# A change to a kernel

A Trainium2 kernel in raw Bass. Each change is traced through the code before it is run; then its result is given, and at the end why.

## The inputs

The reference program's inputs, by name, type and shape:

~~~text
x: float32 [64, 64, 1024]
cond_512: float32 [64, 128]
L0_cond_weights: float32 [4, 64, 64, 3]
L0_cond_biases: float32 [4, 64]
L0_cond_mod_w: float32 [4, 64, 128]
L0_cond_mod_b: float32 [4, 64]
L1_cond_weights: float32 [4, 64, 64, 3]
L1_cond_biases: float32 [4, 64]
L1_cond_mod_w: float32 [4, 64, 128]
L1_cond_mod_b: float32 [4, 64]
L2_cond_weights: float32 [4, 64, 64, 3]
L2_cond_biases: float32 [4, 64]
L2_cond_mod_w: float32 [4, 64, 128]
L2_cond_mod_b: float32 [4, 64]
L3_cond_weights: float32 [4, 64, 64, 3]
L3_cond_biases: float32 [4, 64]
L3_cond_mod_w: float32 [4, 64, 128]
L3_cond_mod_b: float32 [4, 64]
~~~

## The kernel

This version passes the check below. Parts that the changes do not touch are left out, as marked.

~~~python
from contextlib import ExitStack
import numpy as np
import concourse.bass as bass
from concourse import mybir
F32 = mybir.dt.float32
F32R = mybir.dt.float32r
ALU = mybir.AluOpType
ACT = mybir.ActivationFunctionType
IDENT = ACT.Identity
NB, C, L, SD = 64, 64, 1024, 128
NBLK, NLAY, K = 4, 4, 3
NL = NBLK * NLAY
SCALE = 1.0 / float(np.sqrt(C * K ** 2))
EPS = 1e-8
M = L // 2
XW = M + 1
ZPAD = 2
GS = 8
NG = NB // GS
NR = 3
QS = 4
STEPS = [(2 * (p // (2 * NBLK)) + p % 2, (p // 2) % NBLK) for p in range(NG * NBLK)]
NS = len(STEPS)
NN = NS * GS
# ... lines 25 to 36 stand in the diff
ZP, OP, VG, EP = 0, 2, 4, 6
def blur_table():
    t = np.zeros((2 * C, NJ * K), np.float32)
    for half in range(2):
        for j in range(NJ):
            for c in range(K):
                i = 2 * j - 8 - half + 4 + c
# ... lines 44 to 50 stand in the diff
            return ctx.enter_context(nc.sbuf_tensor(name, shape, dt))
# ... lines 52 to 59 stand in the diff
        w0h = sb("w0h", [128, NBLK, 4, C], F32R)
        w0l = sb("w0l", [128, NBLK, 4, C], F32R)
        w2h = sb("w2h", [128, NBLK, 4, C], F32R)
# ... lines 63 to 70 left out
        tab = {n: sb(f"t_{n}", [128, NBLK, NB]) for n in names}
        Bk = sb("Bk", [128, NBLK + 1, NB])
# ... lines 73 to 82 left out
        vl = sb("vl", [128, 2, QS, C], F32R)
# ... lines 84 to 99 stand in the diff
        wsq = xcols(0, LC * K)[0:C].rearrange("p (l t c) -> p l t c", l=NLAY, t=K)
        wsum = wsq[:, :, 0, :]
        ssq = xcols(LC * K, LC)[0:C].rearrange("p (l b) -> p l b", l=NLAY)
# ... lines 103 to 117 stand in the diff
            "Sp", "sq", "Dp", "var", "rcp", "sqrt",
# ... lines 119 to 131 stand in the diff
        def where(n):
            st, i = divmod(n, GS)
            g, k = STEPS[st]
            return st, k, g * GS + i, (g % NR) * GS + i
# ... lines 136 to 145 left out
        def applied(st):
            return sum(1 for p in range(st + 1) if STEPS[p][1] < NBLK - 1)
# ... lines 148 to 150 left out
        def g_at(n):
            q, i = divmod(n + G_LEAD, QS)
# ... lines 153 to 166 stand in the diff
        def _(sp):
            def load(b):
                p, use = pair_of(b)
                if use > 1:
# ... lines 171 to 177 stand in the diff
                p, use = pair_of(b)
# ... lines 179 to 195 stand in the diff
        @block.tensor
        def _(pe):
            fl = ps[:, EP:EP + 2, :].rearrange("p k n -> p (k n)")
            def twice(at, n, a, b, first=True, last=True):
                for h in range(2):
                    m = pe.matmul(fl[h * C:(h + 1) * C, at:at + n], a, b, start=first, stop=last, skip_group_check=True)
                return m
# ... lines 203 to 210 stand in the diff
                elif stage == DEMOD:
                    pe.wait_ge(s["sq"], k + 1)
# ... lines 213 to 215 left out
                elif stage == BIAS_U:
                    pe.wait_ge(s["bv1"], k + 1)
# ... lines 218 to 220 left out
                    if k >= 1:
                        for t in range(K):
                            m = twice(NB, NB, wT[:, k, LT[0], t, :], bv[:, 2, :], t == 0, t == K - 1)
                    m.then_inc(s["bp1"], 1)
# ... lines 225 to 231 stand in the diff
            pe.wait_ge(s["c_small"], 16)
# ... lines 233 to 242 left out
            def conv0(n):
                k, b = where(n)[1], n % 2
                pe.wait_ge(s["xlo"], n + 1)
                if n % GS == 0:
                    pe.wait_ge(s["wl"], k + 1)
# ... lines 248 to 254 left out
            def convg(n):
# ... lines 256 to 260 left out
                if n >= 2:
                    pe.wait_ge(s["xnew"], n - 1)
# ... lines 263 to 267 left out
            def v_products(q):
                k = STEPS[q * QS // GS][1]
                pe.wait_ge(s["w3l"], q + 1)
                pe.wait_ge(s["wl"], k + 1)
# ... lines 272 to 280 left out
            def g_products(q):
                k = STEPS[q * QS // GS][1]
                pe.wait_ge(s["vl"], q + 1)
                pe.wait_ge(s["rt"], k + 1)
                seen = set()
                for jw in range(NJ - 1):
                    for sg in range(4):
                        for o in range(3):
# ... lines 289 to 291 left out
                            bank, at = VG + sr // 2, (sr % 2) * QS * C
# ... lines 293 to 297 left out
                            else:
                                m = stacked(ps[:, bank, at:at + QS * C],
                                            rd[:, k, jw - 1:jw + 1, :], rdl[:, k, jw - 1:jw + 1, :],
# ... lines 301 to 343 stand in the diff
                    conv0(max(n + 1, 0))
# ... lines 345 to 356 left out
                if v_at(n) is not None:
# ... lines 358 to 370 stand in the diff
                elif stage == DEMOD:
# ... lines 372 to 376 left out
            def xhi(n):
                st, k, b, sl = where(n)
                act.wait_ge(s["bv1"], k + 1)
# ... lines 380 to 382 left out
                else:
                    act.wait_ge(s["xnew"], n - 2 * GS + 1)
                    act.wait_ge(s["eap"], applied(st - 2))
# ... lines 386 to 389 left out
            def zhi(n):
                st, k, b, sl = where(n)
                act.wait_ge(s["conv0"], n + 1)
                act.wait_ge(s["tabs"], k + 1)
                if n >= 2:
                    act.wait_ge(s["convg"], n - 1)
                act.activation(zh[n % 2][:, ZPAD:ZPAD + M], ps[:, ZP + n % 2, :], IDENT,
                               bias=tab["bx"][:, k, b:b + 1]).then_inc(s["zhi"], 1)
# ... lines 398 to 404 stand in the diff
                if q >= 1:
                    act.wait_ge(s["V"], q)
                act.activation(w3h[:, :, :, :], w3q[:, :, :, :], ACT.Copy).then_inc(s["w3h"], 1)
            def vhi(q):
# ... lines 409 to 411 left out
                act.activation(vh[:, :, :, :], vf[:, :, :, :], ACT.Copy).then_inc(s["vh"], 1)
            def ghi(h):
# ... lines 414 to 416 left out
                src, dst = gp[:, 2 * (h % 2):2 * (h % 2) + 2, :, :], gh[h % 3]
                act.activation(dst[:, :, 0:8:2, :], src, ACT.Copy).then_inc(s["gh"], 1)
                act.activation(dst[C:128, :, 1:8:2, :], src[0:C], ACT.Copy)
                act.activation(dst[0:C, :, 1:6:2, :], src[C:128, :, 1:4, :], ACT.Copy).then_inc(s["ghs"], 1)
# ... lines 421 to 439 left out
        def _(dve):
            chain = [0]
            def link(ins):
                chain[0] += 1
                ins.then_inc(s["dve_set"], 1)
                dve.wait_ge(s["dve_set"], chain[0])
# ... lines 446 to 448 left out
            def setup(k, stage):
                T = {n: t[:, k, :] for n, t in tab.items()}
                mb, bi = vec[:, 4 * k:4 * k + 4], [vec[:, NL + 4 * k + l:NL + 4 * k + l + 1] for l in range(NLAY)]
                def ch(a):
                    return a.broadcast_to([128, NB])
                if stage == SQUARES:
                    dve.wait_ge(s_taps[k], 16)
                    dve.wait_ge(s_pack[k], 16)
# ... lines 457 to 460 left out
                elif stage == STYLE:
                    dve.wait_ge(s["Sp"], k + 1)
                    link(dve.tensor_tensor(sall, fl[:, 0:4 * NB].rearrange("p (l b) -> p l b", l=NLAY), bc(mb, NB), ALU.add))
                    dve.tensor_tensor(ssq, sall[0:C], sall[0:C], ALU.mult).then_inc(s["sq"], 1)
                elif stage == DEMOD:
                    dve.wait_ge(s["Dp"], k + 1)
                    dve.tensor_scalar(var, fl[:, 512:512 + 4 * NB].rearrange("p (l b) -> p l b", l=NLAY),
                                      SCALE * SCALE, EPS, ALU.mult, ALU.add).then_inc(s["var"], 1)
                    dve.wait_ge(s["var"], k + 1)
                    dve.reciprocal(tmp, var).then_inc(s["rcp"], 1)
# ... lines 471 to 476 left out
                elif stage == TABLES:
                    dve.scalar_tensor_tensor(tmp[:, 0, :], var[:, 0, :], 1.0 / (SCALE * SCALE), dall[:, 0, :],
                                             ALU.mult, ALU.mult)
                    dve.tensor_copy(T["S0"], sall[:, 0, :])
                    dve.tensor_tensor(T["T1"], dall[:, 0, :], dall[:, 1, :], ALU.mult)
# ... lines 482 to 495 stand in the diff
                    link(dve.tensor_tensor(rf[min(t, 1)], w, bc(coef.rearrange("p (j t) -> p j t", t=K)[:, :, t], C),
# ... lines 497 to 499 left out
                elif stage == SPLIT_W:
# ... lines 501 to 504 left out
                    dve.tensor_tensor(w0l[:, k], w0f[:, k], w0h[:, k].bitcast(F32), ALU.subtract).then_inc(s["wl"], 1)
                elif stage == SPLIT_R:
# ... lines 507 to 511 left out
                    dve.tensor_tensor(rl[:, k, :, :], rf[0], rh[:, k, :, :].bitcast(F32),
                                      ALU.subtract).then_inc(s["rt"], 1)
                elif stage == BIAS_U:
# ... lines 515 to 517 left out
                    link(dve.tensor_tensor(bv[:, 1, :], fl[0:C, 0:NB], T["E2"][0:C], ALU.mult))
                    dve.tensor_tensor(bv[:, 1, :], bv[:, 1, :], T["sbb"][0:C], ALU.add).then_inc(s["bv2"], 1)
                elif stage == BIAS_S:
                    dve.wait_ge(s["bp2"], k + 1)
                    link(dve.tensor_tensor(T["c3"], fl[:, 512:512 + NB], T["D3"], ALU.mult))
                    link(dve.tensor_tensor(beta, T["c3"], ch(bi[3]), ALU.add))
                    link(dve.tensor_scalar(T["c3"], T["c3"], -1.0, None, ALU.mult))
                    dve.tensor_tensor(Bk[:, k + 1, :], Bk[:, k, :], beta, ALU.add).then_inc(s["tabs"], 1)
# ... lines 526 to 530 left out
            def xlo(n):
                st, k, b, sl = where(n)
                dve.wait_ge(s["xhi"], n + 1)
                dve.scalar_tensor_tensor(xl[n % 2][:, 0:XW], X[:, sl, :], tab["S0"][:, k, b:b + 1],
                                         xh[n % 2][:, 0:XW].bitcast(F32), ALU.mult, ALU.subtract).then_inc(s["xlo"], 1)
# ... lines 536 to 540 left out
                    .then_inc(s["zlo"], 1)
# ... lines 542 to 548 stand in the diff
                                         ALU.mult, ALU.add).then_inc(s["xnew"], 1)
            def vfull(q):
# ... lines 551 to 556 left out
                dve.tensor_tensor(vf[:, :, :, :], pv, e, ALU.mult).then_inc(s["vf"], 1)
            def vlo(q):
                dve.wait_ge(s["vh"], q + 1)
                hi = vh[:, :, :, :].bitcast(F32)
                dve.tensor_tensor(vh[C:128, 2], vf[0:C, 2], hi[0:C, 2], ALU.subtract)
                dve.tensor_tensor(vl[:, :, :, :], vf[:, 0:2], hi[:, 0:2], ALU.subtract).then_inc(s["vl"], 1)
            def gscale(q):
# ... lines 564 to 569 left out
                dve.tensor_tensor(gp[:, :, :, :], pg, t1, ALU.mult).then_inc(s["gp"], 1)
            def glo(h):
                dve.wait_ge(s["gh"], h + 1)
                dst = gl[h % 3]
                dve.tensor_tensor(dst[:, :, 0:8:2, :], gp[:, 2 * (h % 2):2 * (h % 2) + 2, :, :],
                                  gh[h % 3][:, :, 0:8:2, :].bitcast(F32), ALU.subtract).then_inc(s["glr"], 1)
# ... lines 576 to 612 stand in the diff
                if n >= 1:
# ... lines 614 to 617 left out
                    vlo(v_at(n - 1))
# ... lines 619 to 625 stand in the diff
                for half in range(2):
                    if g_at(n - 1 - half) is not None:
# ... lines 628 to 635 stand in the diff
            counts, open_ = {}, {}
            def sig(ins, name="chp", by=1):
                ins.then_inc(s[name], by)
                counts[name] = open_[name] = counts.get(name, 0) + by
            def fence():
                for name, n in open_.items():
                    pool.wait_ge(s[name], n)
                open_.clear()
# ... lines 644 to 651 stand in the diff
                link(pool.memset(a[0:C, :, 7, :].bitcast(F32), 0.0))
            sig(pool.memset(en[:, :, :, :], 0.0), "z0")
            def w3s(q):
                st, k, b, sl = where(q * QS)
                pool.wait_ge(s["bv1"], k + 1)
                pool.wait_ge(s["w3in"], 16)
# ... lines 658 to 662 left out
            def w3lo(q):
                pool.wait_ge(s["w3h"], q + 1)
                fence()
# ... lines 666 to 756 stand in the diff
                sig(pool.tensor_copy(xv[0:C, :, 1:M + 1:M - 1], ev[0:C]))
                sig(pool.tensor_scalar(xv[0:C, :, 0], Bk[0:C, k + 1, b:b + GS], -1.0, None, ALU.mult), "eap")
                fence()
# ... lines 760 to 766 stand in the diff
                fence()
            w3s(0)
# ... lines 769 to 792 stand in the diff
    nc = bacc.Bacc("TRN2", target_bir_lowering=False, num_devices=1)
    arrays = {}
    def dram(name, a):
        a = np.ascontiguousarray(a)
        arrays[name] = a
        return nc.dram_tensor(name, a.shape, mybir.dt.from_np(a.dtype), kind="ExternalInput").ap()
    x = np.asarray(inputs["x"])
    xin = np.zeros((NB, 128, XW), np.float32)
# ... lines 801 to 819 stand in the diff
            p2[r, h:h + K] = w[2].transpose(0, 2, 1)
# ... lines 821 to 823 left out
            small[r, NB + NL + NLAY * k:NB + NL + NLAY * (k + 1)] = bias.T
# ... lines 825 to 838 stand in the diff
# ... lines 839 to 841 left out
~~~

## The check

Each version is built for the chip and then run in the instruction-level simulator with its race detector on. The run must end, and the outputs must be finite and agree with the reference within bounds. A version can fail by a data race, a semaphore race, a deadlock, NaN or inf, wrong values, a read of memory that it has not written, or a refusal by the build. The simulator fills memory that was never written with NaN and refuses most reads of bytes that still belong to an earlier tile.

## Change 1, to the kernel above

~~~diff
--- before.py
+++ after.py
@@ -25,12 +25,17 @@
 NQ = NN // QS
 V_LEAD, G_LEAD = 6, 4
 EDGE_SLOTS = (3, 4, 6, 7)
+PS = 2 * GS
+BUILD_SLOTS, SETS_SLOT = (11, 14), 15
 SQUARES, STYLE, DEMOD, NEWTON, TABLES, BIAS_U, BIAS_S, SPLIT_W, R_TAP0, R_TAP1, R_TAP2, SPLIT_R = range(12)
 SETUP_SLOTS = {0: (SQUARES,), 1: (STYLE,), 2: (DEMOD,), 3: (NEWTON,), 4: (TABLES,), 5: (BIAS_U, R_TAP0),
                6: (SPLIT_W, R_TAP1), 7: (R_TAP2,), 9: (BIAS_S,), 10: (SPLIT_R,)}
-PACK = NLAY * C + K * C + 4 * C + 4 * C
-TAPS = 3 * K * C + K * C
-SMALL = NB + 2 * NL + 7 * K
+OFF_MW, OFF_W1T, OFF_W2, OFF_WT, OFF_W1N, OFF_W0 = 0, 256, 448, 704, 1280, 1472
+PACK = OFF_WT
+WALL = OFF_W0 + 4 * C
+YT, OT, ST = 0, 8 * C, 17 * C
+NSET = 6 * C
+SMALL = NB + 2 * NL + 7 * K + 2 * 8 * K
 LT = {0: 0, 2: 1, 3: 2}
 NJ = 7
 ALLBLUR = [1, 6, 15, 20, 15, 6, 1]
@@ -44,7 +49,24 @@
                 if -6 <= 2 * j - 8 - half <= 2 and 0 <= i < 7:
                     t[half * C:(half + 1) * C, j * K + c] = ALLBLUR[i] / 32.0
     return t
-def build(nc, x, pack, taps, w3in, small, out):
+def edge_tables():
+    up, down = (0.25, 0.75, 0.75, 0.25), (0.125, 0.375, 0.375, 0.125)
+    y = np.zeros((2, 8, K), np.float32)
+    o = np.zeros((2, 8, K), np.float32)
+    for half in range(2):
+        for tile in range(4):
+            i = tile - 1 if half == 0 else tile
+            for odd in range(2):
+                for t in range(K):
+                    if 0 <= i < 3:
+                        u = 2 * i - 2 + t - odd + 1
+                        if 0 <= u < 4:
+                            y[half, 2 * tile + odd, t] = up[u]
+                    e = 2 * (tile - 1) + half if odd == 0 else 2 * tile + half
+                    if 0 <= e < 6 and 0 <= e - t < 4:
+                        o[half, 2 * tile + odd, t] = down[e - t]
+    return np.concatenate([np.repeat(a.reshape(2, 8 * K), C, axis=0) for a in (y, o)], axis=1)
+def build(nc, x, pack, taps, w3in, small, sets, out):
     ctx = ExitStack()
     with ctx:
         def sb(name, shape, dt=F32):
@@ -52,8 +74,7 @@
         def sem(name):
             return ctx.enter_context(nc.semaphore(name))
         ps = ctx.enter_context(nc.psum_tensor("ps", [128, 8, 512], F32))
-        pk = sb("pk", [128, NBLK, PACK])
-        tp = sb("tp", [C, NBLK, TAPS])
+        pk = sb("pk", [128, NBLK, WALL])
         w3f = sb("w3f", [128, NBLK, 2, C])
         misc = sb("misc", [128, SMALL])
         beta = sb("beta", [128, NB])[:, :]
@@ -84,16 +105,14 @@
         gp = sb("gp", [128, QS, 4, C])
         gh = [sb(f"gh{i}", [128, QS // 2, 8, C], F32R) for i in range(3)]
         gl = [sb(f"gl{i}", [128, QS // 2, 8, C], F32R) for i in range(3)]
-        xe = sb("xe", [C, GS, 2, 7])
-        ze = sb("ze", [C, GS, 2, 7])
-        ue = sb("ue", [C, GS, 2, 13])
-        b1 = sb("b1", [C, GS, 2, 9])
-        b2 = sb("b2", [C, GS, 2, 8])
-        ye = sb("ye", [C, GS, 2, 8])
-        se = sb("se", [C, GS, 2, 8])
-        ve = sb("ve", [C, GS, 2, 5])
-        oe = sb("oe", [128, GS, 2, 2])
-        en = sb("en", [128, 2, GS, 2])
+        xe = sb("xe", [128, PS, 8])
+        ze = sb("ze", [128, PS, 8])
+        ye = sb("ye", [128, PS, 10])
+        se = sb("se", [128, PS, 8])
+        xo = sb("xo", [128, PS, 2])
+        uq = sb("uq", [128, PS])
+        oe = sb("oe", [128, PS, 2])
+        en = sb("en", [128, 2, PS, 2])
         def xcols(lo, n):
             return X[:, 2 * GS:3 * GS, :].rearrange("p s m -> p (s m)")[:, lo:lo + n]
         LC = NLAY * C
@@ -103,15 +122,21 @@
         sall, dall, var, tmp = (xcols(LC * K + (1 + i) * LC, LC).rearrange("p (l b) -> p l b", l=NLAY) for i in range(4))
         bv = xcols(LC * (K + 5), 3 * NB)[0:C].rearrange("p (i b) -> p i b", i=3)
         rf = [xcols(LC * (K + 6) + i * NJ * C, NJ * C).rearrange("p (j c) -> p j c", j=NJ) for i in range(2)]
+        etmp = xcols(LC * (K + 6) + 2 * NJ * C, 8 * C).rearrange("p (j c) -> p j c", j=8)
         styleT = misc[:, 0:NB]
         vec = misc[:, NB:NB + 2 * NL]
-        coef = misc[:, NB + 2 * NL:SMALL]
-        mwT = pk[:, :, 0:LC].rearrange("p k (l c) -> p k l c", l=NLAY)
-        w1T = pk[:, :, LC:LC + K * C].rearrange("p k (t c) -> p k t c", t=K)
-        w2f = pk[:, :, LC + K * C:LC + K * C + 4 * C].rearrange("p k (j c) -> p k j c", j=4)
-        w0f = pk[:, :, LC + K * C + 4 * C:PACK].rearrange("p k (j c) -> p k j c", j=4)
-        wT = tp[:, :, 0:3 * K * C].rearrange("p k (l t c) -> p k l t c", l=3, t=K)
-        w1nat = tp[:, :, 3 * K * C:TAPS]
+        coef = misc[:, NB + 2 * NL:NB + 2 * NL + 7 * K]
+        ecoef = misc[:, NB + 2 * NL + 7 * K:SMALL].rearrange("p (i j t) -> p i j t", i=2, t=K)
+        mwT = pk[:, :, OFF_MW:OFF_W1T].rearrange("p k (l c) -> p k l c", l=NLAY)
+        w1T = pk[:, :, OFF_W1T:OFF_W2].rearrange("p k (t c) -> p k t c", t=K)
+        w2f = pk[:, :, OFF_W2:OFF_WT].rearrange("p k (j c) -> p k j c", j=4)
+        wT2 = pk[:, :, OFF_WT:OFF_W1N].rearrange("p k (l t c) -> p k l t c", l=3, t=K)
+        wT = wT2[0:C]
+        w1n = pk[:, :, OFF_W1N:OFF_W0].rearrange("p k (t c) -> p k t c", t=K)
+        w0f = pk[:, :, OFF_W0:WALL].rearrange("p k (j c) -> p k j c", j=4)
+        yt = pk[:, :, YT:YT + 8 * C].rearrange("p k (j c) -> p k j c", j=8)
+        ot = pk[:, :, OT:OT + 8 * C].rearrange("p k (j c) -> p k j c", j=8)
+        st_ = pk[:, :, ST:ST + NSET].rearrange("p k (j c) -> p k j c", j=6)
         s = {n: sem(f"s_{n}") for n in [
             "c_small", "w3in",
             "wh", "wl", "rt",
@@ -119,13 +144,14 @@
             "bv1", "bp1", "bv2", "bp2", "tabs",
             "z0",
             "xhi", "xlo", "conv0", "zhi", "zlo", "convg", "xnew",
-            "xb", "oed",
+            "xb", "oed", "et",
             "w3q", "w3h", "w3l", "V", "vf", "vh", "vl", "G", "gp", "gh", "ghs", "glr", "gl",
-            "xe", "zE", "zv", "ze", "uE", "uv", "ye", "sE", "sv", "ve", "oE", "ov", "en",
+            "xg", "zE", "zv", "ze", "yE", "yv", "ye", "sE", "sv", "se", "oE", "ov", "en",
             "eap",
             "dve_set", "chp"]}
         s_pack = [sem(f"s_pack{k}") for k in range(NBLK)]
         s_taps = [sem(f"s_taps{k}") for k in range(NBLK)]
+        s_sets = [sem(f"s_sets{k}") for k in range(NBLK)]
         NP = NR * GS // 2
         s_in = [sem(f"s_in{i}") for i in range(NP)]
         s_out = [sem(f"s_out{i}") for i in range(NP)]
@@ -153,14 +179,32 @@
             return q if i == 0 and 0 <= q < NQ else None
         def edge_at(n):
             st, i = divmod(n, GS)
-            if -4 <= n < 0:
-                return 0, n + 4
-            return (st + 1, EDGE_SLOTS.index(i)) if n >= 0 and i in EDGE_SLOTS and st + 1 < NS else (None, None)
+            return (st // 2, EDGE_SLOTS.index(i)) if n >= 0 and st % 2 == 0 and i in EDGE_SLOTS else (None, None)
+        def finished_at(n):
+            st, i = divmod(n, GS)
+            if n < 0:
+                return []
+            done = []
+            if st >= 1 and (st - 1) % 2 == 0 and STEPS[st - 1][1] == NBLK - 1 and i < 4:
+                done += [(st - 1) * GS + 2 * i, (st - 1) * GS + 2 * i + 1]
+            for j in range(GS):
+                s2 = (n - max(j + 2, 4)) // GS
+                if (n - max(j + 2, 4)) % GS == 0 and 0 <= s2 < NS and s2 % 2 == 1 and STEPS[s2][1] == NBLK - 1:
+                    done.append(s2 * GS + j)
+            return done
         def setup_at(n):
             if n < -4:
                 return 0, ((BIAS_U,) if n == FIRST else (BIAS_S,))
             k, i = n // (2 * GS) + 1, n % (2 * GS)
             return (k, SETUP_SLOTS.get(i, ())) if 0 <= n and k < NBLK else (None, ())
+        def build_at(n):
+            if n == -1:
+                return 0, (0, 1)
+            k, i = n // PS + 1, n % PS
+            return (k, (BUILD_SLOTS.index(i),)) if n >= 0 and k < NBLK and i in BUILD_SLOTS else (None, ())
+        def sets_at(n):
+            k, i = (0, 0) if n == 0 else (n // PS + 1, n % PS - SETS_SLOT)
+            return k if i == 0 and k < NBLK else None
         FIRST = -V_LEAD
         block = ctx.enter_context(nc.Block())
         @block.sync
@@ -171,7 +215,7 @@
                     sp.wait_ge(s_out[p], 32 * (use - 1))
                 elif b >= 2 * GS:
                     sp.wait_ge(s["tabs"], NBLK)
-                    sp.wait_ge(s["rt"], NBLK)
+                    sp.wait_ge(s["et"], NBLK)
                 sl = b % (NR * GS)
                 sp.dma_start(X[:, sl:sl + 2, :], x[b:b + 2].rearrange("b p m -> p b m")).then_inc(s_in[p], 16)
             def store(b):
@@ -179,17 +223,21 @@
                 sp.wait_ge(s["oed"], b + 1)
                 sp.dma_start(out[b], X[:, b % (NR * GS), :]).then_inc(s_out[p], 16)
             sp.dma_start(misc[:, :], small).then_inc(s["c_small"], 16)
-            sp.dma_start(tp[:, 0, :], taps[0]).then_inc(s_taps[0], 16)
+            sp.dma_start(pk[:, 0, PACK:WALL], taps[0]).then_inc(s_taps[0], 16)
             for b in range(0, 2 * GS, 2):
                 load(b)
             for k in range(1, NBLK):
-                sp.dma_start(pk[:, k, :], pack[k]).then_inc(s_pack[k], 16)
-                sp.dma_start(tp[:, k, :], taps[k]).then_inc(s_taps[k], 16)
+                sp.dma_start(pk[:, k, 0:PACK], pack[k]).then_inc(s_pack[k], 16)
+                sp.dma_start(pk[:, k, PACK:WALL], taps[k]).then_inc(s_taps[k], 16)
             for n in range(NN + 2):
+                if n < NN and sets_at(n) is not None:
+                    k = sets_at(n)
+                    sp.wait_ge(s["et"], k + 1)
+                    sp.dma_start(pk[:, k, ST:ST + NSET], sets[k]).then_inc(s_sets[k], 16)
+                for m in finished_at(n):
+                    store(where(m)[2])
                 if n < NN and loads_at(n) is not None:
                     load(loads_at(n))
-                if n >= 2 and where(n - 2)[1] == NBLK - 1:
-                    store(where(n - 2)[2])
             for b in range(NB - NR * GS, NB, 2):
                 p, use = pair_of(b)
                 sp.wait_ge(s_out[p], 32 * use)
@@ -203,8 +251,8 @@
             def setup(k, stage):
                 if stage == STYLE:
                     pe.wait_ge(s_pack[k], 16)
-                    if k >= 1:
-                        pe.wait_ge(s["ov"], 2 * k - 1)
+                    if k >= 2:
+                        pe.wait_ge(s["ov"], k - 1)
                     for l in range(NLAY):
                         m = twice(l * NB, NB, mwT[:, k, l, :], styleT)
                     m.then_inc(s["Sp"], 1)
@@ -225,7 +273,7 @@
                 elif stage == BIAS_S:
                     pe.wait_ge(s["bv2"], k + 1)
                     if k >= 1:
-                        pe.wait_ge(s["ov"], 2 * k)
+                        pe.wait_ge(s["ov"], k)
                     for t in range(K):
                         m = twice(512, NB, wT[:, k, LT[3], t, :], bv[:, 1, :], t == 0, t == K - 1)
                     m.then_inc(s["bp2"], 1)
@@ -301,43 +349,45 @@
                                             vh[:, 2, :, :], first, False)
                             seen.add(bank)
                 m.then_inc(s["G"], 1)
-            def edge(st, stage):
-                k = STEPS[st][1]
-                bank = EP + stage % 2
-                started = min(NBLK, (st - 1) // 2 + 2)
-                if stage < 3:
-                    pe.wait_ge(s[("sq", "tabs" if st % 2 == 0 else "var", "bv2")[stage]], started)
-                base = ps[0:C, bank, :]
+            def edge(p, stage):
+                k = STEPS[2 * p][1]
+                started = min(NBLK, p + 2)
                 if stage == 0:
-                    pe.wait_ge(s["xe"], st + 1)
-                    o = base[:, 0:GS * 10].rearrange("p (s e t) -> p s e t", s=GS, e=2)
-                    for t in range(K):
-                        m = pe.matmul(o, wT[:, k, LT[0], t, :], xe[:, :, :, t:t + 5], start=(t == 0), stop=(t == K - 1),
+                    pe.wait_ge(s["xg"], 2 * p + 2)
+                    pe.wait_ge(s["sq"], started)
+                    o = ps[:, EP, 0:PS * 6].rearrange("p (s e c) -> p s e c", s=PS, e=2)
+                    xv = xe[:, :, :].rearrange("p s (e c) -> p s e c", e=2)
+                    for d in range(2):
+                        m = pe.matmul(o, w0f[:, k, 2 * d:2 * d + 2, :], xv[:, :, :, d:d + 3], start=(d == 0), stop=(d == 1),
                                       skip_group_check=True)
                     m.then_inc(s["zE"], 1)
                 elif stage == 1:
-                    pe.wait_ge(s["ze"], st + 1)
-                    even = base[:, 0:GS * 12].rearrange("p (s e t) -> p s e t", s=GS, e=2)
-                    odd = base[:, GS * 12:GS * 22].rearrange("p (s e t) -> p s e t", s=GS, e=2)
-                    w1 = w1nat[:, k, :].rearrange("p (i t) -> p i t", t=K)
-                    pe.matmul(even, w1[:, :, 0], ze[:, :, :, 1:7], start=True, stop=False, skip_group_check=True)
-                    pe.matmul(even, w1[:, :, 2], ze[:, :, :, 0:6], start=False, stop=True, skip_group_check=True)
-                    pe.matmul(odd, w1[:, :, 1], ze[:, :, :, 1:6], start=False, stop=True,
-                              skip_group_check=True).then_inc(s["uE"], 1)
+                    pe.wait_ge(s["ze"], p + 1)
+                    pe.wait_ge(s["var"], started)
+                    pe.wait_ge(s["et"], k + 1)
+                    zv = ze[:, :, :].rearrange("p s (e c) -> p s e c", e=2)
+                    for tile, ab, at in ((0, 0, 0), (2, 0, 1), (1, 1, 1), (3, 1, 2)):
+                        o = ps[:, EP + 1, ab * PS * 4:(ab + 1) * PS * 4].rearrange("p (s e c) -> p s e c", s=PS, e=2)
+                        m = pe.matmul(o, yt[:, k, 2 * tile:2 * tile + 2, :], zv[:, :, :, at:at + 2], start=(tile < 2),
+                                      stop=(tile >= 2), skip_group_check=True)
+                    m.then_inc(s["yE"], 1)
                 elif stage == 2:
-                    pe.wait_ge(s["ye"], st + 1)
-                    o = base[:, 0:GS * 12].rearrange("p (s e t) -> p s e t", s=GS, e=2)
-                    for t in range(K):
-                        m = pe.matmul(o, wT[:, k, LT[2], t, :], ye[:, :, :, t:t + 6], start=(t == 0),
-                                      stop=(t == K - 1), skip_group_check=True)
+                    pe.wait_ge(s["ye"], p + 1)
+                    pe.wait_ge(s["bv2"], started)
+                    pe.wait_ge(s_sets[k], 16)
+                    o = ps[:, EP, 0:PS * 6].rearrange("p (s e c) -> p s e c", s=PS, e=2)
+                    yv = ye[:, :, :].rearrange("p s (e c) -> p s e c", e=2)
+                    for d in range(K):
+                        m = pe.matmul(o, st_[:, k, 2 * d:2 * d + 2, :], yv[:, :, :, d:d + 3], start=(d == 0),
+                                      stop=(d == K - 1), skip_group_check=True)
                     m.then_inc(s["sE"], 1)
                 else:
-                    pe.wait_ge(s["ve"], st + 1)
-                    for h in range(2):
-                        o = ps[h * C:(h + 1) * C, bank, 0:GS * 4].rearrange("p (s e t) -> p s e t", s=GS, e=2)
-                        for t in range(K):
-                            m = pe.matmul(o, wT[:, k, LT[3], t, :], ve[:, :, :, t:t + 3:2], start=(t == 0),
-                                          stop=(t == K - 1), skip_group_check=True)
+                    pe.wait_ge(s["se"], p + 1)
+                    o = ps[:, EP + 1, 0:PS * 2].rearrange("p (s e) -> p s e", s=PS)
+                    sv_ = se[:, :, :].rearrange("p s (e c) -> p s e c", e=2)
+                    for tile in range(4):
+                        m = pe.matmul(o, ot[:, k, 2 * tile:2 * tile + 2, :], sv_[:, :, :, tile], start=(tile == 0),
+                                      stop=(tile == 3), skip_group_check=True)
                     m.then_inc(s["oE"], 1)
             for n in range(FIRST, NN):
                 if 0 < n + 1 < NN or n == -2:
@@ -358,13 +408,14 @@
                     v_products(v_at(n))
         @block.scalar
         def _(act):
-            act.dma_start(pk[:, 0, :], pack[0]).then_inc(s_pack[0], 16)
+            act.dma_start(pk[:, 0, 0:PACK], pack[0]).then_inc(s_pack[0], 16)
             act.dma_start(w3f[:, :, :, :].rearrange("p k j c -> p (k j c)"), w3in).then_inc(s["w3in"], 16)
             def setup(k, stage):
                 if stage == SQUARES:
                     act.wait_ge(s_pack[k], 16)
+                    act.activation(w2h[:, k], w2f[:, k], ACT.Copy)
+                    act.wait_ge(s_taps[k], 16)
                     act.activation(w0h[:, k], w0f[:, k], ACT.Copy)
-                    act.activation(w2h[:, k], w2f[:, k], ACT.Copy)
                     for h in range(2):
                         ins = act.activation(w2d[h * C:(h + 1) * C, k], w2f[0:C, k], ACT.Copy)
                     ins.then_inc(s["wh"], 1)
@@ -398,7 +449,7 @@
             def xb(n):
                 st, k, b, sl = where(n)
                 act.wait_ge(s["xlo"], n + 1)
-                act.wait_ge(s["en"], st + 1)
+                act.wait_ge(s["xg"], st + 1)
                 act.activation(X[:, sl, :], X[:, sl, :], IDENT, bias=Bk[:, NBLK, b:b + 1]).then_inc(s["xb"], 1)
             def w3hi(q):
                 act.wait_ge(s["w3q"], q + 1)
@@ -482,14 +533,14 @@
                     dve.tensor_tensor(T["E1"], sall[:, 2, :], sall[:, 1, :], ALU.mult)
                     dve.tensor_tensor(T["E2"], sall[:, 3, :], dall[:, 2, :], ALU.mult)
                     dve.tensor_copy(T["D3"], dall[:, 3, :])
-                    dve.tensor_tensor(T["ub"], sall[:, 2, :], ch(bi[1]), ALU.mult)
+                    dve.scalar_tensor_tensor(T["ub"], sall[:, 2, :], 2.0, ch(bi[1]), ALU.mult, ALU.mult)
                     link(dve.tensor_tensor(T["sbb"], sall[:, 3, :], ch(bi[2]), ALU.mult))
                     link(dve.tensor_tensor(T["bz"], tmp[:, 0, :], ch(bi[0]), ALU.mult))
                     if k >= 1:
                         dve.tensor_tensor(bv[:, 2, :], sall[0:C, 0, :], Bk[0:C, k, :], ALU.mult)
                     else:
                         dve.tensor_copy(T["bx"], T["bz"])
-                    dve.tensor_scalar(bv[:, 0, :], T["ub"][0:C], 2.0, None, ALU.mult).then_inc(s["bv1"], 1)
+                    dve.tensor_copy(bv[:, 0, :], T["ub"][0:C]).then_inc(s["bv1"], 1)
                 elif stage in (R_TAP0, R_TAP1, R_TAP2):
                     t = stage - R_TAP0
                     w = w1T[:, k, t, :].unsqueeze(1).broadcast_to([128, NJ, C])
@@ -542,7 +593,7 @@
             def xnew(n):
                 st, k, b, sl = where(n)
                 dve.wait_ge(s["convg"], n + 1)
-                dve.wait_ge(s["en"], st + 1)
+                dve.wait_ge(s["xg"], st + 1)
                 if k == NBLK - 1:
                     dve.wait_ge(s["xb"], b + 1)
                 dve.scalar_tensor_tensor(X[:, sl, 1:M], ps[:, OP + n % 2, 1:M], tab["D3"][:, k, b:b + 1], X[:, sl, 1:M],
@@ -576,37 +627,31 @@
                 dve.wait_ge(s["glr"], h + 1)
                 dve.tensor_copy(dst[C:128, :, 1:8:2, :], dst[0:C, :, 0:8:2, :].bitcast(F32))
                 dve.tensor_copy(dst[0:C, :, 1:6:2, :], dst[C:128, :, 2:8:2, :].bitcast(F32)).then_inc(s["gl"], 1)
-            def edge(st, stage):
-                g, k = STEPS[st]
+            def edge(p, stage):
+                g, k = STEPS[2 * p]
                 b = g * GS
-                base = ps[0:C, EP + stage % 2, :]
-                def t(name, n):
-                    return tab[name][0:C, k, b:b + GS].unsqueeze(2).unsqueeze(3).broadcast_to([C, GS, 2, n])
+                def t(name, *shape):
+                    a = tab[name][:, k, b:b + PS]
+                    for _ in shape:
+                        a = a.unsqueeze(len(a.shape))
+                    return a.broadcast_to([128, PS, *shape])
                 if stage == 0:
-                    dve.wait_ge(s["zE"], st + 1)
-                    dve.tensor_tensor(ze[:, :, :, 1:6], base[:, 0:GS * 10].rearrange("p (s e t) -> p s e t", s=GS, e=2),
-                                      t("bz", 5), ALU.add).then_inc(s["zv"], 1)
+                    dve.wait_ge(s["zE"], p + 1)
+                    dve.tensor_tensor(ze[:, :, 1:7], ps[:, EP, 0:PS * 6].rearrange("p (s c) -> p s c", s=PS),
+                                      t("bz", 6), ALU.add).then_inc(s["zv"], 1)
                 elif stage == 1:
-                    dve.wait_ge(s["uE"], st + 1)
-                    dve.tensor_tensor(ue[:, :, :, 1:12:2], base[:, 0:GS * 12].rearrange("p (s e t) -> p s e t", s=GS, e=2),
-                                      t("E1", 6), ALU.mult)
-                    dve.tensor_tensor(ue[:, :, :, 2:12:2], base[:, GS * 12:GS * 22].rearrange("p (s e t) -> p s e t", s=GS, e=2),
-                                      t("E1", 5), ALU.mult).then_inc(s["uv"], 1)
+                    dve.wait_ge(s["yE"], p + 1)
+                    dve.tensor_tensor(ye[:, :, 1:9].rearrange("p s (q a) -> p s q a", a=2),
+                                      ps[:, EP + 1, 0:PS * 8].rearrange("p (a s q) -> p s q a", a=2, s=PS),
+                                      t("E1", 4, 2), ALU.mult).then_inc(s["yv"], 1)
                 elif stage == 2:
-                    dve.wait_ge(s["sE"], st + 1)
-                    sv_ = base[:, 0:GS * 12].rearrange("p (s e t) -> p s e t", s=GS, e=2)
-                    for e in range(2):
-                        ins = dve.scalar_tensor_tensor(se[:, :, e, 2 - 2 * e:8 - 2 * e], sv_[:, :, e, :], 0.25,
-                                                       tab["E2"][0:C, k, b:b + GS].unsqueeze(2).broadcast_to([C, GS, 6]),
-                                                       ALU.mult, ALU.mult)
-                    ins.then_inc(s["sv"], 1)
+                    dve.wait_ge(s["sE"], p + 1)
+                    dve.tensor_tensor(se[:, :, 1:7], ps[:, EP, 0:PS * 6].rearrange("p (s c) -> p s c", s=PS),
+                                      t("E2", 6), ALU.mult).then_inc(s["sv"], 1)
                 else:
-                    dve.wait_ge(s["oE"], st + 1)
-                    o = ps[:, EP + 1, 0:GS * 4].rearrange("p (s t) -> p s t", s=GS)
-                    dve.scalar_tensor_tensor(oe[:, :, :, :].rearrange("p s e t -> p s (e t)"), o, 0.125,
-                                             tab["D3"][:, k, b:b + GS].unsqueeze(2).broadcast_to([128, GS, 4]),
-                                             ALU.mult, ALU.mult) \
-                        .then_inc(s["ov"], 1)
+                    dve.wait_ge(s["oE"], p + 1)
+                    dve.tensor_tensor(oe[:, :, :], ps[:, EP + 1, 0:PS * 2].rearrange("p (s e) -> p s e", s=PS),
+                                      t("D3", 2), ALU.mult).then_inc(s["ov"], 1)
             for n in range(FIRST, NN):
                 if 0 <= n + 2 < NN:
                     xlo(n + 2)
@@ -619,7 +664,7 @@
                 k, stages = setup_at(n)
                 for stage in stages:
                     setup(k, stage)
-                if n >= -2 and edge_at(n)[0] is not None:
+                if edge_at(n)[0] is not None:
                     edge(*edge_at(n))
                 if v_at(n) is not None:
                     vfull(v_at(n))
@@ -628,8 +673,6 @@
                         glo(2 * g_at(n - 1 - half) + half)
                 if g_at(n) is not None:
                     gscale(g_at(n))
-                if n < -2 and edge_at(n)[0] is not None:
-                    edge(*edge_at(n))
             xnew(NN - 1)
         @block.gpsimd
         def _(pool):
@@ -644,8 +687,8 @@
             def link(ins):
                 sig(ins)
                 fence()
-            for a in (xe, ze, ue, ye, se):
-                link(pool.memset(a[:, :, :, :], 0.0))
+            for a in (xe, ze, ye, se):
+                link(pool.memset(a[:, :, :], 0.0))
             for a in (zh[0], zh[1], zl[0], zl[1]):
                 link(pool.memset(a[:, :].bitcast(F32), 0.0))
             for a in gh + gl:
@@ -666,91 +709,80 @@
                 hi = w3h[:, :, :, :].bitcast(F32)
                 link(pool.tensor_tensor(w3h[C:128, 1], w3q[C:128, 1], hi[C:128, 1], ALU.subtract))
                 sig(pool.tensor_tensor(w3l[:, :, :], w3q[:, 0], hi[:, 0], ALU.subtract), "w3l")
+            def build(k, i):
+                pool.wait_ge(s["rt"], k + 1)
+                pool.wait_ge(s["wl"], k + 1)
+                pool.wait_ge(s["bp2"], k + 1)
+                dst, src = ((yt[:, k], w1n[:, k]), (ot[:, k], wT2[:, k, LT[3]]))[i]
+                for t in range(K):
+                    w = src[:, t, :].unsqueeze(1).broadcast_to([128, 8, C])
+                    c = ecoef[:, i, :, t].unsqueeze(2).broadcast_to([128, 8, C])
+                    link(pool.tensor_tensor(etmp if t else dst, w, c, ALU.mult))
+                    if t:
+                        sig(pool.tensor_tensor(dst, dst, etmp, ALU.add), "et" if i == 1 and t == K - 1 else "chp")
+                        fence()
             def x_ends(st):
                 g, k = STEPS[st]
                 return X[:, (g % NR) * GS:(g % NR + 1) * GS, :]
-            def edge_x(st):
+            def gather(st):
                 g, k = STEPS[st]
-                b = g * GS
+                b, r = g * GS, slice((st % 2) * GS, (st % 2 + 1) * GS)
                 if k == 0:
                     for i in range(0, GS, 2):
                         p, use = pair_of(b + i)
                         pool.wait_ge(s_in[p], 16 * use)
-                else:
-                    pool.wait_ge(s["xnew"], GS * (st - 1))
-                    pool.wait_ge(s["eap"], applied(st - 2))
-                if st >= 1:
-                    pool.wait_ge(s["zE"], st)
+                pool.wait_ge(s["tabs"], k + 1)
+                if st >= 2:
+                    pool.wait_ge(s["zE"], st // 2)
                 xv = x_ends(st)
-                for e in range(2):
-                    lo, hi = (slice(1, 4), slice(0, 3)) if e == 0 else (slice(M - 2, M + 1), slice(M - 3, M))
-                    at = 1 - e
-                    sig(pool.tensor_tensor(xe[:, :, e, at + 1:at + 6:2], xv[0:C, :, lo],
-                                       Bk[0:C, k, b:b + GS].unsqueeze(2).broadcast_to([C, GS, 3]), ALU.add))
-                    fence()
-                    link(pool.tensor_tensor(xe[:, :, e, at:at + 5:2], xv[C:128, :, hi],
-                                            Bk[C:128, k, b:b + GS].unsqueeze(2).broadcast_to([C, GS, 3]), ALU.add))
-                xf = xe[:, :, :, :].rearrange("p s e t -> p s (e t)")
-                sig(pool.tensor_tensor(xf, xf, tab["S0"][0:C, k, b:b + GS].unsqueeze(2).broadcast_to([C, GS, 14]),
-                                   ALU.mult), "xe")
-            def edge_z(st):
-                g, k = STEPS[st]
+                for e, lo in ((0, 0), (1, M - 3)):
+                    sig(pool.tensor_tensor(xe[:, r, 4 * e:4 * e + 4], xv[:, :, lo:lo + 4],
+                                           Bk[:, k, b:b + GS].unsqueeze(2).broadcast_to([128, GS, 4]), ALU.add))
+                c3 = tab["c3"][:, k, b:b + GS].unsqueeze(2).broadcast_to([128, GS, 2])
+                sig(pool.tensor_scalar(uq[:, r], tab["ub"][:, k, b:b + GS], -0.125, None, ALU.mult))
+                fence()
+                sig(pool.tensor_tensor(xo[0:C, r], xv[0:C, :, 1:M + 1:M - 1], c3[0:C], ALU.add))
+                sig(pool.tensor_tensor(xo[C:128, r], xv[C:128, :, 0:M:M - 1], c3[C:128], ALU.add))
+                fence()
+                if k == NBLK - 1:
+                    sig(pool.tensor_tensor(xo[:, r], xo[:, r], Bk[:, NBLK, b:b + GS].unsqueeze(2).broadcast_to([128, GS, 2]),
+                                           ALU.add))
+                sig(pool.tensor_tensor(xe[:, r], xe[:, r], tab["S0"][:, k, b:b + GS].unsqueeze(2).broadcast_to([128, GS, 8]),
+                                       ALU.mult), "xg")
+                fence()
+            def edge_z(p):
+                g, k = STEPS[2 * p]
                 b = g * GS
-                pool.wait_ge(s["zv"], st + 1)
-                zf = ze[:, :, :, :].rearrange("p s e t -> p s (e t)")
-                sig(pool.tensor_tensor(zf, zf, tab["T1"][0:C, k, b:b + GS].unsqueeze(2).broadcast_to([C, GS, 14]),
-                                   ALU.mult), "ze")
-            def blur(dst, src, n, off, last, name):
-                a1, a2 = b1[:, :, :, 0:n + 2], b2[:, :, :, 0:n + 1]
-                for e in range(2):
-                    o = off[e]
-                    ins = pool.tensor_tensor(a1[:, :, e, :], src[:, :, e, o:o + n + 2], src[:, :, e, o + 1:o + n + 3], ALU.add)
-                    sig(ins)
-                fence()
-                link(pool.tensor_tensor(a2, b1[:, :, :, 0:n + 1], b1[:, :, :, 1:n + 2], ALU.add))
-                for e in range(2):
-                    o = last[e]
-                    ins = pool.tensor_tensor(dst[:, :, e, o:o + n], b2[:, :, e, 0:n], b2[:, :, e, 1:n + 1], ALU.add)
-                    sig(ins, name if e else "chp")
-            def edge_u(st):
-                g, k = STEPS[st]
+                pool.wait_ge(s["zv"], p + 1)
+                zf = ze[:, :, 1:7]
+                sig(pool.tensor_tensor(zf, zf, tab["T1"][:, k, b:b + PS].unsqueeze(2).broadcast_to([128, PS, 6]), ALU.mult), "ze")
+            def edge_y(p):
+                g, k = STEPS[2 * p]
                 b = g * GS
-                pool.wait_ge(s["uv"], st + 1)
-                uv = ue[:, :, :, 1:12]
-                link(pool.tensor_tensor(uv, uv, tab["ub"][0:C, k, b:b + GS].unsqueeze(2).unsqueeze(3)
-                                        .broadcast_to([C, GS, 2, 11]), ALU.add))
-                blur(ye, ue, 7, (0, 3), (1, 0), "ye")
-            def edge_s(st):
-                g, k = STEPS[st]
+                pool.wait_ge(s["yv"], p + 1)
+                yf = ye[:, :, 1:9]
+                link(pool.tensor_tensor(yf, yf, tab["ub"][:, k, b:b + PS].unsqueeze(2).broadcast_to([128, PS, 8]), ALU.add))
+                sig(pool.tensor_tensor(ye[0:C, :, 1], ye[0:C, :, 1], uq[0:C], ALU.add))
+                sig(pool.tensor_tensor(ye[C:128, :, 8], ye[C:128, :, 8], uq[C:128], ALU.add), "ye")
+                fence()
+            def edge_s(p):
+                g, k = STEPS[2 * p]
                 b = g * GS
-                pool.wait_ge(s["sv"], st + 1)
-                for e in range(2):
-                    sv_ = se[:, :, e, 2 - 2 * e:8 - 2 * e]
-                    ins = pool.tensor_tensor(sv_, sv_, tab["sbb"][0:C, k, b:b + GS].unsqueeze(2).broadcast_to([C, GS, 6]), ALU.add)
-                    sig(ins)
-                fence()
-                blur(ve, se, 5, (0, 0), (0, 0), "ve")
-            def edge_o(st):
-                g, k = STEPS[st]
-                b = g * GS
-                xv = x_ends(st)
-                pool.wait_ge(s["ov"], st + 1)
-                of = oe[:, :, :, :].rearrange("p s e t -> p s (e t)")
-                link(pool.tensor_tensor(of, of, tab["c3"][:, k, b:b + GS].unsqueeze(2).broadcast_to([128, GS, 4]), ALU.add))
-                ev = en[:, st % 2, :, :]
-                sig(pool.tensor_tensor(ev[0:C], oe[0:C, :, :, 1], xv[0:C, :, 1:M + 1:M - 1], ALU.add))
-                fence()
-                ins = pool.tensor_tensor(ev[C:128], oe[C:128, :, :, 0], xv[C:128, :, 0:M:M - 1], ALU.add)
-                if k == NBLK - 1:
-                    link(ins)
-                    ins = pool.tensor_tensor(ev, ev, Bk[:, NBLK, b:b + GS].unsqueeze(2).broadcast_to([128, GS, 2]), ALU.add)
-                sig(ins, "en")
-                fence()
+                pool.wait_ge(s["sv"], p + 1)
+                sf = se[:, :, 1:7]
+                sig(pool.tensor_tensor(sf, sf, tab["sbb"][:, k, b:b + PS].unsqueeze(2).broadcast_to([128, PS, 6]), ALU.add), "se")
+            def edge_o(p):
+                pool.wait_ge(s["ov"], p + 1)
+                fence()
+                sig(pool.tensor_tensor(en[:, p % 2], oe[:, :, :], xo[:, :, :], ALU.add), "en")
+                fence()
+            def ends_of(st):
+                return en[:, st // 2 % 2, (st % 2) * GS:(st % 2 + 1) * GS, :]
             def edge_apply(st):
                 g, k = STEPS[st]
                 b = g * GS
                 pool.wait_ge(s["xnew"], GS * (st + 1))
-                xv, ev = x_ends(st), en[:, st % 2, :, :]
+                xv, ev = x_ends(st), ends_of(st)
                 fence()
                 link(pool.tensor_copy(xv[C:128, :, 0:M:M - 1], ev[C:128]))
                 link(pool.tensor_scalar(xv[C:128, :, M], Bk[C:128, k + 1, b:b + GS], -1.0, None, ALU.mult))
@@ -760,7 +792,7 @@
             def finish(n):
                 st, k, b, sl = where(n)
                 pool.wait_ge(s["xnew"], n + 1)
-                ev = en[:, st % 2, b % GS, :]
+                ev = ends_of(st)[:, b % GS, :]
                 fence()
                 sig(pool.tensor_copy(X[C:128, sl, 0:M:M - 1], ev[C:128]))
                 sig(pool.tensor_copy(X[0:C, sl, 1:M + 1:M - 1], ev[0:C]), "oed")
@@ -769,24 +801,27 @@
             w3lo(0)
             for n in range(FIRST, NN):
                 st, i = divmod(n, GS)
-                if n >= 2 and where(n - 2)[1] == NBLK - 1:
-                    finish(n - 2)
-                if n < 0:
-                    for at, stage in ((-5, edge_x), (-4, edge_z), (-3, edge_u), (-2, edge_s), (-1, edge_o)):
-                        if n == at:
-                            stage(0)
+                for m in finished_at(n):
+                    finish(m)
+                if n == -2:
+                    gather(0)
                 if n >= 1 and n % GS == 1 and st >= 1 and STEPS[st - 1][1] < NBLK - 1:
                     edge_apply(st - 1)
-                if n >= 0 and st + 1 < NS:
-                    for at, stage in ((2, edge_x), (3, edge_z), (4, edge_u), (6, edge_s), (7, edge_o)):
-                        if i == at:
-                            stage(st + 1)
+                if n >= 0 and i == 2 and st + 1 < NS:
+                    gather(st + 1)
+                if edge_at(n)[0] is not None:
+                    p, stage = edge_at(n)
+                    (edge_z, edge_y, edge_s, edge_o)[stage](p)
                 if v_at(n + 1) is not None and v_at(n + 1) > 0:
                     w3lo(v_at(n + 1))
                 if v_at(n + 2) is not None and v_at(n + 2) > 0:
                     w3s(v_at(n + 2))
-            finish(NN - 2)
-            finish(NN - 1)
+                k, parts = build_at(n)
+                for part in parts:
+                    build(k, part)
+            for n in (NN, NN + 1):
+                for m in finished_at(n):
+                    finish(m)
 def kernel(**inputs):
     import concourse.bacc as bacc
     from concourse.bass_utils import run_bass_kernel_spmd
@@ -801,19 +836,21 @@
     xin[:, 0:C, 1:] = x[:, :, 1::2]
     xin[:, C:128, 0:M] = x[:, :, 0::2]
     pack = np.zeros((NBLK, 128, PACK), np.float32)
-    taps = np.zeros((NBLK, C, TAPS), np.float32)
+    taps = np.zeros((NBLK, 128, WALL - PACK), np.float32)
+    sets = np.zeros((NBLK, 128, 6, C), np.float32)
     w3in = np.zeros((128, NBLK, 2, C), np.float32)
     small = np.zeros((128, SMALL), np.float32)
     small[:, 0:NB] = np.asarray(inputs["cond_512"]).T
-    small[:, NB + 2 * NL:] = blur_table()
+    small[:, NB + 2 * NL:NB + 2 * NL + 7 * K] = blur_table()
+    small[:, NB + 2 * NL + 7 * K:] = edge_tables()
     for k in range(NBLK):
         w, bias, mw, mb = (np.asarray(inputs[f"L{k}_cond_{what}"]) for what in ("weights", "biases", "mod_w", "mod_b"))
         wt = w.transpose(0, 3, 2, 1)
         p = pack[k]
         p[:, 0:NLAY * C] = mw.transpose(2, 0, 1).reshape(SD, NLAY * C)
         p1 = p[:, NLAY * C:NLAY * C + K * C].reshape(128, K, C)
-        p2 = p[:, NLAY * C + K * C:NLAY * C + K * C + 4 * C].reshape(128, 4, C)
-        p0 = p[:, NLAY * C + K * C + 4 * C:].reshape(128, 4, C)
+        p2 = np.zeros((128, 4, C), np.float32)
+        p0 = np.zeros((128, 4, C), np.float32)
         for h in range(2):
             r = slice(h * C, (h + 1) * C)
             p1[r] = wt[1].transpose(1, 0, 2)
@@ -825,14 +862,19 @@
         p0[0:C, 0], p0[0:C, 2], p0[0:C, 3] = wt[0, 0], wt[0, 2], wt[0, 1]
         p0[C:128, 0], p0[C:128, 1], p0[C:128, 3] = wt[0, 1], wt[0, 0], wt[0, 2]
         p[:, NLAY * C:NLAY * C + K * C] = p1.reshape(128, K * C)
-        p[:, NLAY * C + K * C:NLAY * C + K * C + 4 * C] = p2.reshape(128, 4 * C)
-        p[:, NLAY * C + K * C + 4 * C:] = p0.reshape(128, 4 * C)
-        for l, at in LT.items():
-            taps[k, :, at * K * C:(at + 1) * K * C] = wt[l].transpose(1, 0, 2).reshape(C, K * C)
-        taps[k, :, 3 * K * C:] = w[1].reshape(C, C * K)
+        p[:, OFF_W2:OFF_WT] = p2.reshape(128, 4 * C)
+        taps[k, :, OFF_W0 - PACK:] = p0.reshape(128, 4 * C)
+        for h in range(2):
+            r = slice(h * C, (h + 1) * C)
+            for l, at in LT.items():
+                taps[k, r, at * K * C:(at + 1) * K * C] = wt[l].transpose(1, 0, 2).reshape(C, K * C)
+            taps[k, r, 3 * K * C:4 * K * C] = w[1].transpose(0, 2, 1).reshape(C, K * C)
+        sets[k, C:128, 0] = sets[k, 0:C, 3] = wt[2, 0]
+        sets[k, 0:C, 2] = sets[k, C:128, 3] = wt[2, 1]
+        sets[k, 0:C, 5] = sets[k, C:128, 2] = wt[2, 2]
     out = nc.dram_tensor("out_x", (NB, 128, XW), F32, kind="ExternalOutput").ap()
     build(nc, dram("x_in", xin), dram("pack_in", pack), dram("taps_in", taps),
-          dram("w3_in", w3in.reshape(128, NBLK * 2 * C)), dram("small_in", small), out)
+          dram("w3_in", w3in.reshape(128, NBLK * 2 * C)), dram("small_in", small), dram("sets_in", sets.reshape(NBLK, 128, NSET)), out)
     r = run_bass_kernel_spmd(nc, [arrays], core_ids=[0])
     got = np.asarray(r.results[0]["out_x"])
     y = np.empty((NB, C, L), np.float32)
~~~

### Trace

1. Hunks in order.
 - Constants: one weight buffer `pk` of WALL = 1728 columns, with YT 0, OT 512, ST 1088.
 - `edge_tables` and the `sets` input are new.
 - `tp` and the blur scratch go. `xe, ze, ye, se` get 128 partitions and PS = 16 rows; `xo, uq` are new.
 - `etmp` is new in X slots 16–23. Views `wT2, w1n, yt, ot, st_` are new.
 - Semaphores: `xe, uE, uv, ve` out; `et, xg, yE, yv, se, s_sets` in.
 - Schedule: `edge_at` per pair, plus `finished_at`, `build_at`, `sets_at`.
 - SP: load wait on `et`, stores moved, sets DMAs added. PE: `ov` counts and a new `edge`.
 - ACT: w0h waits `s_taps`; `xb` waits `xg`. DVE: `ub` doubled, new `edge`, `xnew` waits `xg`.
 - Pool: `build`, `gather`, new edge stages, `finish` by list. Host packing follows.

2. Space. The old PACK + TAPS was 960 + 768 = 1728 columns, equal to WALL. The edge buffers shrink from 1104 to 688 floats, and `misc` grows by 48. `etmp` spans 3200 to 3712, after `rf` and inside 8·513 = 4104. Space closes.

3. Does `build` overwrite weights still in use?
 - yt covers 0:512 (mwT, w1T, start of w2f). ot covers 512:1024 (rest of w2f, wT layer 0, most of layer 1). Sources w1n (1280:1472) and wT2 layer 2 (1088:1280) are disjoint from both.
 - mwT is read by STYLE and wT by the bias stages; `pool.wait_ge(s["bp2"], k + 1)` follows those PE matmuls.
 - The R taps read w1T on DVE before `rt`. The w2f copies on ACT precede `wh`, and `wl` comes from subtracting w0h, an ACT result.
 - Every build multiply and add is fenced.

4. Does the sets DMA (1088:1472) hit the build sources too soon? SP runs `sp.wait_ge(s["et"], k + 1)`, and `et` rises on the last add of part 1, after part 0 read w1n. PE waits `s_sets[k]` in stage 2. Sets issue at n = 0, 15, 31, 47; builds end at n = -1, 14, 30, 46; edges need them at n = 6, 22, 38, 54. The orders agree.

5. PSUM banks EP and EP+1. For p = 0: stage 0 at n = 3 waits sq ≥ 2 (STYLE k=1, n = 1, already read). Stage 1 waits var ≥ 2, after the DEMOD read. BIAS_U at n = 5 waits bv1, produced on DVE at n = 4, after DVE read stage 0 at n = 3. Stage 2 waits bv2. BIAS_S k=1 at n = 9 waits ov ≥ 1. STYLE k=2 at n = 17 waits ov ≥ 1, k=3 at n = 33 waits ov ≥ 2, given at n = 23. Later pairs: stage 0 follows PE's wait on `se`, hence `sv`; stage 1 follows `ze`, hence DVE past its earlier `ov`. No open overlap.

6. Accumulation in stage 1: tile order 0, 2, 1, 3, start on 0 and 1. Tile 1's start clears the bank's bits, and the Trainium skill's PSUM page says that spoils a group still open there. Tile 2 has already closed the first group, and the columns are disjoint (0:64, 64:128). It holds.

7. Values.
 - Stage 0: p0 slots 0, 2 give x[2m-1]t0 + x[2m]t1 + x[2m+1]t2; slots 1, 3 give the odd output. Columns M-3..M serve the right end.
 - Stage 1: old u[2j+t] += w_t z[j], y[n] = Σ up[a] u[n+a-1], so a = 2j+t-n+1. Tile 0 at column c, half 1: j = 2c-1, i = 0, output pair 2c. Tile 2, half 0: j = 2c, i = 1, the same pair. Tiles 1 and 3 give 2c+1. The DVE view places these at ye 1..8 in order.
 - `ub` is now 2b; an end sample lacks one 1/4 tap, so 2b·(1-0.125), which is `uq`, at column 1 half 0 and column 8 half 1.
 - Stage 2: the sets give y[2c-1]t0 + y[2c]t1 + y[2c+1]t2 and the odd partner.
 - Stage 3: for x[1], a = idx - t; for x[0], a = idx + 2 - t. The table has e = 2(tile-1)+half for out half 0 and 2·tile+half for half 1, matching `xo` halves (columns 1, M against 0, M-1). The factors 0.25 and 0.125 moved into the tables.

8. `gather` lost its xnew and `eap` waits. For gather(st+1), step st-1 is the same group's previous block; `edge_apply(st - 1)` runs on Pool at i = 1, waits `xnew` GS·st and ends fenced, before i = 2. xe reuse waits `zE` ≥ st//2. `xnew` and `xb` wait `xg` ≥ st+1, so xo sees the old X. It closes.

9. In `edge_y`, the add on ye[0:C] raises only `chp` and the ye[C:128] add raises `ye`. Could PE see a stale lower half? The skill's GPSIMD page has an instruction complete when all eight cores are done, and each core takes instructions in turn, so the second completion covers the first. The kept `finish` pair signals the same way.

10. Finishing order. Store waits `oed` ≥ b+1, so finishes must run by b. g0 finishes at n = 56..59 (two each), g1 at n = 60..65: in order. The last group reaches 257; Pool's tail covers 256 and 257, and SP's `range(NN + 2)` does too. `en` for a pair is ready at i = 7 of the even step, before either use.

11. Can SP block itself? A load of b ≥ 24 waits `s_out`, whose store is on the same queue. Group 3's gather is at n = 66 and g0's stores at n = 56..59, pair by pair; stores now precede loads in each trip, which fits loads at those trips. A load of b 16 to 23 waits `et` ≥ 4, which needs the k=2 sets DMA at SP n = 31, so it must come later than that and by n = 58. The body of `loads_at` is left out, so this stays unproved either way.

12. `xe, ze, ye, se` outer columns are zeroed by memset; `xo, uq, oe` are wholly written before reading. The new Pool stages' operands are fp32 in SBUF, and no Pool operand is in PSUM.

13. Forecast: no fault follows from the printed lines. The riskiest access is `build` and the sets DMA writing over live weights, closed by `pool.wait_ge(s["bp2"], k + 1)` and `sp.wait_ge(s["et"], k + 1)`. The remaining doubt is a hang through the unseen load schedule. A pass is expected.

Verdict before the run: it passes the check (chance of passing: 82 in 100).

### Result

The version passed the check. It also gave the right result on a Trainium2 chip.

## Why change 1 passed

A near version failed with a data race:

~~~text
RaceCondition: Single-core race (core 0)
READ(t_c3) without proper synchronization with prior op WRITE(t_c3) which is DVE instruction #153, but this READ is only synchronized with DVE instructions through #147.
Prior Instruction I-12946 : DVE TensorScalarPtr wait:S[s_dve_set]>=39 out=[dt.float32@t_c3_set+64:[[256, 128], [1, 64]]] in=[dt.float32@t_c3_set+64:[[256, 128], [1, 64]], -1] op0=AluOpType.mult reverse0=False op1=AluOpType.bypass reverse1=False apply_transpose=False is_tensor_scalar_addr=False is_scalar_tensor_tensor=False is_tensor_tensor_scan=False negate_second_output=False  update:S[s_dve_set]++1
[cut]
~~~

From that version to this one:

~~~diff
--- before.py
+++ after.py
@@ -732,4 +732,5 @@
                         p, use = pair_of(b + i)
                         pool.wait_ge(s_in[p], 16 * use)
+                pool.wait_ge(s["tabs"], k + 1)
                 if st >= 2:
                     pool.wait_ge(s["zE"], st // 2)
~~~

The place where it could most easily have broken is `gather`, the new Pool stage that now reads the block's `c3` table early. `gather(st + 1)` runs at `i == 2`, so `gather(2)` (group 0, k = 1) falls at n = 10. DVE's BIAS_S for k = 1 is placed at n = 9. Its last write of `c3` is the -1.0 multiply, and `tabs` rises only on the later `Bk` add.

`pool.wait_ge(s["tabs"], k + 1)` therefore demands tabs ≥ 2 before `xo` takes `c3`. The multiply is itself closed by `link`, so the count covers it.

The near version differs by that line alone. Its message names the write as I-12946, a `mult` by -1 at `t_c3_set+64`, which is the k = 1 slice of 64 columns. The READ was ordered only through DVE #147, short of #153. The part of the message shown does not print the reader; it is likely the `xo[0:C, r]` add. The other gates, `zE` ≥ 1 and `edge_apply(0)`'s `xnew` ≥ 8, name no BIAS_S result.

The rule comes from the message and the code: a cross-engine read needs a wait that the write's own increment, or one of a later instruction ordered after the write, meets.

The trace in hindsight. The forecast was right, but no step named the line that holds it. Step 8 is the nearest: it checks the X, `xe` and `xo` hazards of `gather` and leaves out its table reads and the `tabs` wait. Step 13 ranks `build` and the sets DMA as riskiest; the near version failed in `gather`.

One clause of step 7 is false as worded: `uq` holds only the correction -0.125·`ub`, that is -0.25b, and the end sample's 2b·(1-0.125) is `ub` plus `uq`; its conclusion stands. The schedule counts of steps 4, 5 and 10 and the space sums of step 2 agree with the code.

Step 3's case for the `w2f` copies rests on the left-out wait in SPLIT_W: `w0h` is written before the `w2d` copies, so its result does not cover them; `wh` does. Step 11 left the load schedule open; the result settles that SP does not hang.

To carry over. When a change moves work on one engine to an earlier slot, list every per-block table it now reads, and check for a wait on the semaphore that the table's last writer, or a later instruction ordered after it, raises for that block.
